# A change to a kernel

A Trainium2 kernel in raw Bass. Each change is traced through the code before it is run; then its result is given, and at the end why.

## The inputs

The reference program's inputs, by name, type and shape:

~~~text
L0_attn_hidden_states: float32 [2, 512, 512]
L0_attn_w_qa: float32 [512, 192]
L0_attn_g_qa: float32 [192]
L0_attn_w_qb: float32 [192, 6144]
L0_attn_w_kva: float32 [512, 128]
L0_attn_g_kva: float32 [64]
L0_attn_w_kvb: float32 [64, 8192]
L0_attn_w_o: float32 [4096, 512]
L0_ffn_lora_A: float32 [8, 16, 512]
L0_ffn_lora_B: float32 [8, 512, 16]
L0_ffn_W: float32 [512, 512]
L0_ffn_bias: float32 [512]
L0_ffn_lora_weights: float32 [8]
L0_c: float32 [2, 512]
L0_wmod: float32 [512, 3072]
~~~

## The kernel

This version passes the check below. Parts that the changes do not touch are left out, as marked.

~~~python
from contextlib import ExitStack
import numpy as np
import concourse.bass as bass
from concourse import mybir
B, S, H = 2, 512, 512
NH = 32
QR, KVR, RD, ND, VD = 192, 64, 64, 128, 128
P = 128
QT = S // P
TT = B * QT
HC = H // P
QRB = QR - P
PAIRS = NH // 2
UNITS = 2 * B
TILES = UNITS * QT
LW = 2 * P + P
WQ_COLS = 2 * P + KVR
WO_COLS = P + H
SCALING = (ND + RD) ** -0.5
EPS_LN, EPS_RMS = 1e-5, 1e-6
SHIFT_A, SCALE_A, GATE_A, SHIFT_B, SCALE_B, GATE_B = range(6)
LEAD_LOAD_WQ = 36
LEAD_ABSORB = 29
LEAD_SPLIT = 29
LEAD_Q = 24
LEAD_Q_RAW = 23
LEAD_Q_COS = 22
LEAD_ROPE = 22
LEAD_Q_HI = 21
LEAD_Q_LO = 20
LEAD_S = 18
LEAD_EXP = 17
LEAD_NORM = 16
LEAD_T = 15
LEAD_LOW = 14
LEAD_LOAD_WO = 13
LEAD_PV = 11
LEAD_X = 10
LEAD_X_HI = 9
LEAD_X_LO = 8
LEAD_VO = 1
OUT_SLOTS = (5, 6, 7, 9, 10, 11, 13, 14)
RAMP = 3
def build(nc, x, w_lat, g_lat_q, g_lat_k, wq_pack, rope_pack, wo_pack, lora_a, lora_b, lora_w,
# ... lines 45 to 47 left out
    ALU = mybir.AluOpType
    ACT = mybir.ActivationFunctionType
    AX_X = mybir.AxisListType.X
# ... lines 51 to 54 left out
    with ctx:
        def sb(name, shape, dt=fp32, where=ctx):
            return where.enter_context(nc.sbuf_tensor(name, shape, dt))
        def sem(name):
            return ctx.enter_context(nc.semaphore(name))
        xs = sb("xs", [P, TT, H])
        acc = sb("acc", [P, TT, H])
        h_t = sb("h_t", [P, B, HC, S])
        ident = sb("ident", [P, P])
# ... lines 64 to 67 left out
        gates = sb("gates", [P, 2, B, H])
        modc = sb("modc", [P, 4, HC, B])
        stats = sb("stats", [P, TT, 6])
        mv = sb("mv", [P, TT, 2])
        sd = sb("sd", [P, TT])
        rs = sb("rs", [P, TT])
        w_eff = sb("w_eff", [P, HC, H])
        bias_b = sb("bias_b", [P, H])
# ... lines 76 to 80 left out
        qb_hi = sb("qb_hi", [P, B, S], f32r)
        qb_lo = sb("qb_lo", [P, B, S], f32r)
        first = ExitStack()
        wm = sb("wm", [P, 3, HC, H], where=first)
        w_l = sb("w_l", [P, HC, LW], where=first)
        tok = sb("tok", [P, TT, LW], where=first)
        kp = sb("kp", [P, TT, P], where=first)
        c_col = sb("c_col", [P, HC, B], where=first)
        e_col = sb("e_col", [P, HC, B], where=first)
        s_col = sb("s_col", [P, HC, B], where=first)
        s_bc = sb("s_bc", [P, HC, B, P], where=first)
        first.close()
        pt_hi = sb("pt_hi", [P, 2, QT, S], f32r)
        pt_lo = sb("pt_lo", [P, 2, QT, S], f32r)
        x_low = sb("x_low", [P, B, S])
        x_f = sb("x_f", [P, B, S])
        x_hi = sb("x_hi", [P, B, S], f32r)
        x_lo = sb("x_lo", [P, B, S], f32r)
        m_hi = sb("m_hi", [P, H], f32r)
        m_lo = sb("m_lo", [P, H], f32r)
# ... lines 101 to 108 left out
        wh = sb("wh", [P, 2, 2, P], f32r)
        wl = sb("wl", [P, 2, P], f32r)
        wo_in = sb("wo_in", [P, 2, WO_COLS])
        one = sb("one", [P, 1])
        neg_max = sb("neg_max", [P, 4])
        row_sum = sb("row_sum", [P, 4])
        row_rec = sb("row_rec", [P, 4])
        gate_abs = sb("gate_abs", [P, 2, B, H])
        lora_a_sb = sb("lora_a_sb", [P, H])
        lora_b_sb = sb("lora_b_sb", [P, H])
        lora_w_sb = sb("lora_w_sb", [P, 1])
        ssq = sb("ssq", [P, TT, 2])
        nrm = sb("nrm", [P, TT, 2])
        junk = gate_abs[:, :, :, :].rearrange("p k b (h n) -> p (k b h) n", h=2)
        k_rot = sb("k_rot", [P, QT, RD])
        ps = [ctx.enter_context(nc.psum_tensor(f"ps{i}", [P, S], fp32)) for i in range(8)]
        s_bank, t_bank = ps[0:2], ps[2:4]
        pv_bank = ps[4:6]
        out_bank = ps[6]
        q_bank = ps[7]
        ld_x = [sem(f"ld_x{b}") for b in range(B)]
        ld_ident, ld_c, ld_wl, ld_small, ld_lora = (sem(n) for n in ("ld_ident", "ld_c", "ld_wl", "ld_small", "ld_lora"))
        ld_mod = [sem(f"ld_mod{i}") for i in range(6)]
# ... lines 132 to 134 left out
        e_ready, silu_ready, silu_bc, modc_done, modc_ready = (
            sem(n) for n in ("e_ready", "silu_ready", "silu_bc", "modc_done", "modc_ready"))
# ... lines 137 to 139 left out
        kq_ready, kq_turned, kqt_hi, kqt_lo, kc_ready = (sem(n) for n in ("kq_ready", "kq_turned", "kqt_hi", "kqt_lo", "kc_ready"))
        gate_done, gate_copied, gates_ready, lora_b_ready, lora_done, w_eff_ready = (
            sem(n) for n in ("gate_done", "gate_copied", "gates_ready", "lora_b_ready", "lora_done", "w_eff_ready"))
        acc_zero, res_ready, ffn_done, y_biased, y_gated, y_ready = (
            sem(n) for n in ("acc_zero", "res_ready", "ffn_done", "y_biased", "y_gated", "y_ready"))
        xn2_ready, xt2_done, ht2_ready, var2_ready, sd2_ready = (
            sem(n) for n in ("xn2_ready", "xt2_done", "ht2_ready", "var2_ready", "sd2_ready"))
        absorbed, w_copied, wh_done, wl_ready, wb_ready, rot_clear = (
            sem(n) for n in ("absorbed", "w_copied", "wh_done", "wl_ready", "wb_ready", "rot_clear"))
        q_done, q_raw_ready, q_cos_ready, q_rotated, q_added, q_hi_ready, q_lo_ready = (
# ... lines 150 to 152 left out
        t_done, t_hi_ready, t_lo_ready, pv_done, x_low_ready, x_ready, x_hi_ready, x_lo_ready = (
            sem(n) for n in ("t_done", "t_hi_ready", "t_lo_ready", "pv_done", "x_low_ready", "x_ready", "x_hi_ready",
                             "x_lo_ready"))
        vo_done, m_hi_ready, m_lo_ready, o_done, o_added = (
            sem(n) for n in ("vo_done", "m_hi_ready", "m_lo_ready", "o_done", "o_added"))
        block = ctx.enter_context(nc.Block())
        def item(it, slot, lead, per_step=TILES):
            ahead, local = divmod(slot + lead, per_step)
            step = it + ahead
            if isinstance(step, int) and not 0 <= step < PAIRS:
                return None
            return step, local
        def wait_count(eng, semaphore, count):
            if not isinstance(count, int) or count > 0:
                eng.wait_ge(semaphore, count)
        def run_steps(eng, step):
            for it in range(-RAMP, 0):
                step(it)
            with eng.Fori(0, PAIRS - RAMP) as it:
                step(it)
            for it in range(PAIRS - RAMP, PAIRS):
                step(it)
        def unit_of(tile):
            return tile // QT, tile % QT
        def head_batch(u):
            return divmod(u, B)
        def half(hl):
            return slice(hl * KVR, (hl + 1) * KVR)
        def on_scalar(tile):
            return tile % QT == QT - 1
# ... lines 183 to 187 left out
        def _(sp):
            sp.dma_start(ident[:, :], ident_in).then_inc(ld_ident, 16)
            sp.dma_start(xs[:, 0:QT, :], x_v[:, 0]).then_inc(ld_x[0], 16)
            sp.dma_start(c_col[:, :, :], c_t.rearrange("(c p) b -> p c b", p=P)).then_inc(ld_c, 16)
            sp.dma_start(wm[:, 0], w_mod_v[SCALE_A]).then_inc(ld_mod[SCALE_A], 16)
            sp.dma_start(wm[:, 1], w_mod_v[SHIFT_A]).then_inc(ld_mod[SHIFT_A], 16)
            sp.dma_start(w_l[:, :, :], w_lat.rearrange("(c p) n -> p c n", p=P)).then_inc(ld_wl, 16)
            sp.dma_start(xs[:, QT:TT, :], x_v[:, 1]).then_inc(ld_x[1], 16)
            sp.dma_start(ropek[:, :, :, :], rope_k).then_inc(ld_small, 16)
            sp.dma_start(ropeq[:, :, :], rope_q).then_inc(ld_small, 16)
            sp.dma_start(gq[:, :], g_lat_q).then_inc(ld_small, 16)
            sp.dma_start(gk[:, :], g_lat_k.partition_broadcast(P)).then_inc(ld_small, 16)
            sp.dma_start(bias_b[:, :], bias.partition_broadcast(P)).then_inc(ld_small, 16)
            sp.dma_start(wm[:, 2], w_mod_v[SCALE_B]).then_inc(ld_mod[SCALE_B], 16)
            sp.dma_start(lora_a_sb[:, :], lora_a).then_inc(ld_lora, 16)
            sp.dma_start(lora_b_sb[:, :], lora_b).then_inc(ld_lora, 16)
            sp.dma_start(lora_w_sb[:, :], lora_w).then_inc(ld_lora, 16)
            sp.dma_start(w_eff[:, :, :], w_ffn_t.rearrange("(c p) n -> p c n", p=P)).then_inc(ld_lora, 16)
            for buf, section in ((0, SHIFT_B), (1, GATE_A), (2, GATE_B)):
                sp.wait_ge(mod_used[buf], 1)
                sp.dma_start(wm[:, buf], w_mod_v[section]).then_inc(ld_mod[section], 16)
            def step(it):
                for slot in range(TILES):
                    at = item(it, slot, LEAD_LOAD_WQ)
                    if at and at[1] == 0:
                        g, _ = at
                        wait_count(sp, wl_ready, 2 * g)
                        wait_count(sp, wb_ready, 2 * g)
                        sp.dma_start(wq_in[:, :, :], wq_pack[g]).then_inc(ld_wq, 16)
                        for ab in range(2):
                            sp.dma_start(w_f[:, :, ab, KVR:P], rope_pack[g][:, :, ab]).then_inc(ld_wq, 16)
                    at = item(it, slot, LEAD_LOAD_WO)
                    if at and at[1] == 0:
                        g, _ = at
                        wait_count(sp, vo_done, g)
                        sp.dma_start(wo_in[:, :, :], wo_pack[g]).then_inc(ld_wo, 16)
                    at = item(it, slot, LEAD_Q_RAW)
                    if at and at[1] % QT == 0:
                        g, tile = at
                        n = UNITS * g + tile // QT
                        sp.wait_ge(q_raw_ready, n + 1)
                        sp.dma_start(q_rot[64:96, :], q_raw[96:128, :]).then_inc(rot_moved, 16)
                        sp.dma_start(q_rot[96:128, :], q_raw[64:96, :]).then_inc(rot_moved, 16)
            sp.wait_ge(rot_clear, 1)
            run_steps(sp, step)
            for tt in range(TT):
                sp.wait_ge(y_ready, tt + 1)
                sp.dma_start(out_v[:, tt, :], acc[:, tt, :]).then_inc(stored, 16)
            sp.wait_ge(stored, 16 * TT)
        @block.tensor
        def _(pe):
            mm = nc.tensor.matmul
            def turn_x(b, ready, count, done, banks):
                pe.wait_ge(ready, count)
                for c in range(HC):
                    for t in range(QT):
                        last = nc.tensor.transpose(banks[c][:, t * P:(t + 1) * P],
                                                   acc[:, QT * b + t, c * P:(c + 1) * P], ident[:, :])
                    last.then_inc(done, 1)
            def mod_columns(bank, place, buf, section):
                pe.wait_ge(ld_mod[section], 16)
                for n in range(HC):
                    col = (place * HC + n) * B
                    for k in range(HC):
                        last = mm(bank[:, col:col + B], wm[:, buf, k, n * P:(n + 1) * P], s_col[:, k, :],
                                  start=(k == 0), stop=(k == HC - 1))
                last.then_inc(mod_used[buf], 1)
# ... lines 255 to 275 left out
                        src = kp[:, tt, :] if j == 0 else tok[:, tt, (j - 1) * P:j * P]
                        last = nc.tensor.transpose(ps[QT * b + j][:, t * P:(t + 1) * P], src, ident[:, :])
                    last.then_inc(kq_turned, 1)
            mod_columns(ps[3], 0, 2, SCALE_B)
            mod_columns(ps[3], 1, 0, SHIFT_B)
            pe.wait_ge(silu_bc, 1)
            pe.wait_ge(kqt_lo, 3)
            for buf, section, kind in ((1, GATE_A, 0), (2, GATE_B, 1)):
                pe.wait_ge(ld_mod[section], 16)
                for b in range(B):
                    bank = (ps[0], ps[1], ps[2], ps[7])[2 * kind + b]
                    for k in range(HC):
                        last = mm(bank[:, :], s_bc[:, k, b, :], wm[:, buf, k, :], start=(k == 0), stop=(k == HC - 1))
                    last.then_inc(gate_done, 1)
            pe.wait_ge(lora_b_ready, 1)
            pe.wait_ge(kqt_lo, 6)
            pe.wait_ge(modc_ready, 2)
            for c in range(HC):
                mm(ps[3 + c][:, :], lora_a_sb[:, c * P:(c + 1) * P], lora_b_sb[:, :],
                   start=True, stop=True).then_inc(lora_done, 1)
            pe.wait_ge(gate_copied, 2 * 2 * B)
            pe.wait_ge(w_eff_ready, HC)
            pe.wait_ge(kc_ready, B)
            pe.nop().then_inc(o_done, TT)
            def step(it):
                for slot in range(TILES):
                    at = item(it, slot, LEAD_T)
                    if at:
                        g, tile = at
                        n = TILES * g + tile
# ... lines 306 to 369 left out
                                      start=(t == 0 and j == 0), stop=(t == QT - 1 and j == QT - 1))
                        if t == QT - 1:
                            last.then_inc(pv_done, 1)
                    if slot in OUT_SLOTS and item(it, slot, 0):
                        m = OUT_SLOTS.index(slot)
                        b, t = divmod(m, QT)
                        if m == 0:
                            pe.wait_ge(m_lo_ready, it + 1)
                        else:
                            pe.wait_ge(o_added, TT + TT * it + m)
                        if t == 0:
                            pe.wait_ge(x_hi_ready, B * it + b + 1)
                            pe.wait_ge(x_lo_ready, B * it + b + 1)
                        cols = slice(t * P, (t + 1) * P)
                        mm(out_bank[:, :], x_lo[:, b, cols], m_hi[:, :], start=True, stop=False)
                        mm(out_bank[:, :], x_hi[:, b, cols], m_lo[:, :], start=False, stop=False)
                        mm(out_bank[:, :], x_hi[:, b, cols], m_hi[:, :], start=False, stop=True).then_inc(o_done, 1)
                    for hl in range(2):
                        at = item(it, slot, LEAD_VO - 2 * hl)
                        if at and at[1] == 0:
                            g, _ = at
                            if hl == 0:
                                pe.wait_ge(ld_wo, 16 * (g + 1))
                                pe.wait_ge(o_added, TT + TT * g)
                            last = mm(out_bank[:, :], wo_in[:, hl, 0:P], wo_in[:, hl, P:WO_COLS],
                                      start=(hl == 0), stop=(hl == 1))
                            if hl == 1:
                                last.then_inc(vo_done, 1)
            run_steps(pe, step)
            for b in range(B):
                if b:
                    pe.wait_ge(ht2_ready, HC * b)
                turn_x(b, xn2_ready, QT * (b + 1), xt2_done, ps[0:4])
                pe.wait_ge(ht2_ready, HC * (b + 1))
                if b == 0:
                    pe.wait_ge(o_added, TT + TT * PAIRS)
                for t in range(QT):
                    n = QT * b + t
                    if n >= 4:
                        pe.wait_ge(y_biased, n - 3)
                    for c in range(HC):
                        last = mm(ps[4 + n % 4][:, :], h_t[:, b, c, t * P:(t + 1) * P], w_eff[:, c, :],
                                  start=(c == 0), stop=(c == HC - 1))
                    last.then_inc(ffn_done, 1)
        @block.vector
        def _(dve):
            v = nc.vector
            chain = [0]
            def link(ins):
                chain[0] += 1
                ins.then_inc(ve, 1)
                dve.wait_ge(ve, chain[0])
# ... lines 422 to 436 left out
            def modulate(b, c, bank, turned, count, kind, done):
                dve.wait_ge(turned, count)
                v.tensor_scalar(h_t[:, b, c, :], bank[:, :], modc[:, 2 * kind, c, b:b + 1],
                                modc[:, 2 * kind + 1, c, b:b + 1], ALU.mult, ALU.add).then_inc(done, 1)
# ... lines 441 to 486 left out
            for b in range(B):
# ... lines 488 to 490 left out
                for j, (hi, lo) in enumerate(((qa_hi, qa_lo), (qb_hi, qb_lo))):
                    dve.wait_ge(kqt_hi, 3 * b + 2 + j)
                    v.scalar_tensor_tensor(lo[:, b, :], ps[QT * b + 1 + j][:, :], gq[:, j:j + 1],
                                           hi[:, b, :].bitcast(fp32), ALU.mult, ALU.subtract).then_inc(kqt_lo, 1)
            dve.wait_ge(mod_used[0], 2)
            v.tensor_scalar(modc[:, 2], ps[3][:, 0:HC * B].rearrange("p (n b) -> p n b", b=B), 1.0, None, ALU.add)
            link(v.tensor_copy(modc[:, 3], ps[3][:, HC * B:2 * HC * B].rearrange("p (n b) -> p n b", b=B)))
            v.nop().then_inc(modc_ready, 1)
            dve.wait_ge(ld_lora, 16 * 4)
            v.tensor_scalar(lora_b_sb[:, :], lora_b_sb[:, :], lora_w_sb[:, 0:1], 2.0, ALU.mult,
                            ALU.mult).then_inc(lora_b_ready, 1)
            for c in range(HC):
                dve.wait_ge(lora_done, c + 1)
                v.tensor_tensor(w_eff[:, c, :], ps[3 + c][:, :], w_eff[:, c, :], ALU.add).then_inc(w_eff_ready, 1)
            v.nop().then_inc(o_added, TT)
            def step(it):
                for slot in range(TILES):
                    at = item(it, slot, LEAD_LOW)
                    if at:
                        g, tile = at
                        u, t = unit_of(tile)
                        dve.wait_ge(t_hi_ready, TILES * g + tile + 1)
                        v.tensor_tensor(pt_lo[:, u % 2, :, t * P:(t + 1) * P],
                                        t_bank[tile % 2][:, :].rearrange("p (j q) -> p j q", q=P),
                                        pt_hi[:, u % 2, :, t * P:(t + 1) * P].bitcast(fp32),
                                        ALU.subtract).then_inc(t_lo_ready, 1)
                    if slot - 1 in OUT_SLOTS and item(it, slot, 0):
                        m = OUT_SLOTS.index(slot - 1)
                        dve.wait_ge(o_done, TT + TT * it + m + 1)
                        if m == 0 and isinstance(it, int):
                            dve.wait_ge(acc_zero, 1)
                        v.tensor_tensor(acc[:, m, :], out_bank[:, :], acc[:, m, :], ALU.add).then_inc(o_added, 1)
                    at = item(it, slot, LEAD_EXP)
                    if at:
                        g, tile = at
                        dve.wait_ge(exp_done, TILES * g + tile + 1)
                        v.reciprocal(row_rec[:, tile % 4:tile % 4 + 1],
                                     row_sum[:, tile % 4:tile % 4 + 1]).then_inc(rec_ready, 1)
                    at = item(it, slot, LEAD_S)
                    if at:
                        g, tile = at
                        dve.wait_ge(s_done, TILES * g + tile + 1)
                        v.reduce_max(neg_max[:, tile % 4:tile % 4 + 1], s_bank[tile % 2][:, :], AX_X,
                                     negate=True).then_inc(max_ready, 1)
                    at = item(it, slot, LEAD_Q_COS)
                    if at and at[1] % QT == 0:
                        g, tile = at
                        n = UNITS * g + tile // QT
                        dve.wait_ge(q_raw_ready, n + 1)
                        wait_count(dve, q_hi_ready, n)
                        wait_count(dve, q_lo_ready, n)
                        v.tensor_tensor(q_f[:, :], q_bank[:, :], ropeq[:, 0, :], ALU.mult).then_inc(q_cos_ready, 1)
                    at = item(it, slot, LEAD_X)
                    if at and at[1] % QT == QT - 1:
                        g, tile = at
                        u, _ = unit_of(tile)
                        hl, b = head_batch(u)
                        dve.wait_ge(x_low_ready, UNITS * g + u + 1)
                        if hl == 0:
                            wait_count(dve, x_lo_ready, B * (g - 1) + b + 1)
                        v.tensor_tensor(x_f[half(hl), b, :], pv_bank[u % 2][0:KVR, :], x_low[half(hl), b, :],
                                        ALU.add).then_inc(x_ready, 1)
                    at = item(it, slot, LEAD_VO - 4)
                    if at and at[1] == 0:
                        g, _ = at
                        dve.wait_ge(m_hi_ready, g + 1)
                        v.tensor_tensor(m_lo[:, :], out_bank[:, :], m_hi[:, :].bitcast(fp32),
                                        ALU.subtract).then_inc(m_lo_ready, 1)
                    for hl in range(2):
                        at = item(it, slot, LEAD_SPLIT - 1 - 4 * hl)
                        if at and at[1] == 0:
                            g, _ = at
                            dve.wait_ge(wh_done, 2 * g + hl + 1)
                            v.tensor_tensor(wh[QRB:P, hl, 1, :], w_f[QRB:P, hl, 1, :],
                                            wh[QRB:P, hl, 1, :].bitcast(fp32), ALU.subtract).then_inc(wb_ready, 1)
            run_steps(dve, step)
            dve.wait_ge(o_added, TT + TT * PAIRS)
            dve.wait_ge(gates_ready, 2 * B)
            for b in range(B):
                for tt in range(QT * b, QT * b + QT):
                    last = v.tensor_tensor(acc[:, tt, :], acc[:, tt, :], gates[:, 0, b, :], ALU.mult)
                link(last)
                for tt in range(QT * b, QT * b + QT):
                    last = v.tensor_tensor(xs[:, tt, :], xs[:, tt, :], acc[:, tt, :], ALU.add)
                link(last)
                layer_norm(b, var2_ready, sd2_ready, xn2_ready)
                for c in range(2):
                    modulate(b, c, ps[c], xt2_done, HC * b + c + 1, 1, ht2_ready)
            for tt in range(TT):
                dve.wait_ge(ffn_done, tt + 1)
                v.tensor_tensor(acc[:, tt, :], ps[4 + tt % 4][:, :], bias_b[:, :], ALU.add).then_inc(y_biased, 1)
                if tt:
                    dve.wait_ge(y_gated, tt)
                    v.tensor_tensor(acc[:, tt - 1, :], acc[:, tt - 1, :], xs[:, tt - 1, :], ALU.add).then_inc(y_ready, 1)
            dve.wait_ge(y_gated, TT)
            v.tensor_tensor(acc[:, TT - 1, :], acc[:, TT - 1, :], xs[:, TT - 1, :], ALU.add).then_inc(y_ready, 1)
        @block.scalar
        def _(act):
            a = nc.scalar
            def modulate(b, c, bank, turned, count, kind, done):
                act.wait_ge(turned, count)
                a.activation(h_t[:, b, c, :], bank[:, :], ACT.Identity, scale=modc[:, 2 * kind, c, b:b + 1],
                             bias=modc[:, 2 * kind + 1, c, b:b + 1]).then_inc(done, 1)
            act.wait_ge(ld_c, 16)
            a.activation(e_col[:, :, :], c_col[:, :, :], ACT.Exp, scale=-1.0).then_inc(e_ready, 1)
# ... lines 596 to 613 left out
            for b in range(B):
                act.wait_ge(kq_turned, 3 * b + 1)
                a.activation(kt_hi[:, b, :], ps[QT * b][:, :], ACT.Copy).then_inc(kqt_hi, 1)
                for j, hi in enumerate((qa_hi, qb_hi)):
                    act.wait_ge(kq_turned, 3 * b + 2 + j)
                    a.activation(hi[:, b, :], ps[QT * b + 1 + j][:, :], ACT.Identity,
                                 scale=gq[:, j:j + 1]).then_inc(kqt_hi, 1)
            for kind in range(2):
                for b in range(B):
                    act.wait_ge(gate_done, 2 * kind + b + 1)
                    bank = (ps[0], ps[1], ps[2], ps[7])[2 * kind + b]
                    a.activation(gates[:, kind, b, :], bank[:, :], ACT.Copy).then_inc(gate_copied, 1)
                    a.activation(gate_abs[:, kind, b, :], bank[:, :], ACT.Abs).then_inc(gate_copied, 1)
            def step(it):
                for slot in range(TILES):
                    at = item(it, slot, LEAD_EXP)
                    if at:
                        g, tile = at
                        n = TILES * g + tile
                        r = tile % 4
                        act.wait_ge(max_ready, n + 1)
                        wait_count(act, t_done, n - 3)
                        a.activation(probs[:, r, :], s_bank[tile % 2][:, :], ACT.Exp, bias=neg_max[:, r:r + 1],
                                     accum_out=row_sum[:, r:r + 1]).then_inc(exp_done, 1)
# ... lines 638 to 691 left out
                    if at and at[1] % QT == 0:
                        g, tile = at
                        u, _ = unit_of(tile)
                        n = UNITS * g + u
                        act.wait_ge(q_added, n + 1)
                        wait_count(act, s_done, QT * (n - 1))
                        a.activation(q_hi[:, u % 2, :], q_f[:, :], ACT.Copy).then_inc(q_hi_ready, 1)
            run_steps(act, step)
            for b in range(B):
                act.wait_ge(var2_ready, b + 1)
                a.activation(sd[:, QT * b:QT * b + QT], sd[:, QT * b:QT * b + QT], ACT.Sqrt).then_inc(sd2_ready, 1)
                for c in range(2, HC):
                    modulate(b, c, ps[c], xt2_done, HC * b + c + 1, 1, ht2_ready)
        @block.gpsimd
        def _(pool):
            gp = nc.gpsimd
            chain = [0]
            def link(ins):
                chain[0] += 1
                ins.then_inc(pool_step, 1)
                pool.wait_ge(pool_step, chain[0])
            link(gp.memset(one[:, :], 1.0))
            gp.memset(q_rot[:, :], 0.0).then_inc(rot_clear, 1)
            for kind in range(2):
                for b in range(B):
                    pool.wait_ge(gate_copied, 2 * (2 * kind + b + 1))
                    gate, mag = gates[:, kind, b, :], gate_abs[:, kind, b, :]
                    gp.tensor_scalar(mag, mag, 0.25, None, ALU.max)
                    link(gp.tensor_scalar(gate, gate, 0.0, None, ALU.is_ge))
                    link(gp.tensor_scalar(gate, gate, 2.0, -1.0, ALU.mult, ALU.add))
                    gp.tensor_tensor(gate, gate, mag, ALU.mult).then_inc(gates_ready, 1)
            pool.wait_ge(xt_done, TT)
            gp.memset(acc[:, :, :], 0.0).then_inc(acc_zero, 1)
            def step(it):
                for slot in range(TILES):
                    at = item(it, slot, LEAD_EXP)
                    if at and not on_scalar(at[1]):
                        g, tile = at
                        r = tile % 4
                        pool.wait_ge(rec_ready, TILES * g + tile + 1)
                        gp.tensor_tensor(probs[:, r, :], probs[:, r, :],
                                         row_rec[:, r:r + 1].broadcast_to((P, S)), ALU.mult).then_inc(normed, 1)
                    at = item(it, slot, LEAD_ROPE)
                    if at and at[1] % QT == 0:
                        g, tile = at
                        n = UNITS * g + tile // QT
                        pool.wait_ge(rot_moved, 32 * (n + 1))
                        gp.tensor_tensor(q_rot[:, :], q_rot[:, :], ropeq[:, 1, :],
                                         ALU.mult).then_inc(q_rotated, 1)
                        pool.wait_ge(q_rotated, n + 1)
                        pool.wait_ge(q_cos_ready, n + 1)
                        gp.tensor_tensor(q_f[:, :], q_f[:, :], q_rot[:, :],
                                         ALU.add).then_inc(q_added, 1)
                    at = item(it, slot, LEAD_Q_LO)
                    if at and at[1] % QT == 0:
                        g, tile = at
                        u, _ = unit_of(tile)
                        pool.wait_ge(q_hi_ready, UNITS * g + u + 1)
                        gp.tensor_tensor(q_lo[:, u % 2, :], q_f[:, :], q_hi[:, u % 2, :].bitcast(fp32),
                                         ALU.subtract).then_inc(q_lo_ready, 1)
                    at = item(it, slot, LEAD_X_LO)
                    if at and at[1] % QT == QT - 1 and at[1] // QT >= B:
                        g, tile = at
                        b = tile // QT % B
                        pool.wait_ge(x_hi_ready, B * g + b + 1)
                        gp.tensor_tensor(x_lo[:, b, :], x_f[:, b, :], x_hi[:, b, :].bitcast(fp32),
                                         ALU.subtract).then_inc(x_lo_ready, 1)
                    for hl in range(2):
                        at = item(it, slot, LEAD_SPLIT - 4 * hl)
                        if at and at[1] == 0:
                            g, _ = at
                            if hl == 0:
                                pool.wait_ge(w_copied, g + 1)
                                pool.wait_ge(ld_wq, 48 * (g + 1))
                            wait_count(pool, q_done, UNITS * (g - 1) + 2 * hl + 2)
                            gp.tensor_tensor(wh[:, hl, :, :].rearrange("p a c -> p (a c)"),
                                             w_f[:, hl, :, :].rearrange("p a c -> p (a c)"),
                                             one[:, :].broadcast_to((P, 2 * P)), ALU.mult).then_inc(wh_done, 1)
                            pool.wait_ge(wh_done, 2 * g + hl + 1)
                            gp.tensor_tensor(wl[:, hl, :], w_f[:, hl, 0, :], wh[:, hl, 0, :].bitcast(fp32),
                                             ALU.subtract).then_inc(wl_ready, 1)
            run_steps(pool, step)
            for tt in range(TT):
                pool.wait_ge(y_biased, tt + 1)
                gp.tensor_tensor(acc[:, tt, :], acc[:, tt, :], gates[:, 1, tt // QT, :], ALU.mult).then_inc(y_gated, 1)
def rope_tables():
    exponent = np.arange(0, RD, 2, dtype=np.float32) / np.float32(RD)
    inv_freq = np.float32(1.0) / np.power(10000.0, exponent.astype(np.float64)).astype(np.float32)
# ... lines 780 to 787 left out
def kernel(**inputs):
# ... lines 789 to 800 left out
    def pairs(t):
        return t.reshape(PAIRS, 2, *t.shape[1:]).swapaxes(1, 2)
# ... lines 803 to 807 left out
    arrays = {
        "x": a["attn_hidden_states"],
        "w_lat": np.concatenate([w_qa, w_qa[:, P:], a["attn_w_kva"]], 1),
        "g_lat_q": np.stack([g_qa[:P], np.tile(g_qa[P:], 2)], 1),
# ... lines 812 to 828 left out
    args = [nc.dram_tensor(name, value.shape, mybir.dt.from_np(value.dtype), kind="ExternalInput").ap()
            for name, value in arrays.items()]
    out = nc.dram_tensor("out", (B, S, H), mybir.dt.float32, kind="ExternalOutput").ap()
# ... lines 832 to 834 left out
~~~

## The check

Each version is built for the chip and then run in the instruction-level simulator with its race detector on. The run must end, and the outputs must be finite and agree with the reference within bounds. A version can fail by a data race, a semaphore race, a deadlock, NaN or inf, wrong values, a read of memory that it has not written, or a refusal by the build. The simulator fills memory that was never written with NaN and refuses most reads of bytes that still belong to an earlier tile. The race detector takes semaphore waits and drains, with what follows from them, as order. Queue order serves between TensorE's matmuls and transposes, except in the row-tile case below; on another engine it does not order a compute instruction's write after an earlier compute instruction's read, whatever the distance. It also counts as data races, when nothing orders them, two engines on one PSUM bank and 32-partition quadrant, reads included; two matmuls from different row tiles of one tiling mode into one bank and quadrant; and two Pool instructions in which different Q7 cores both read or both write the same 16 partitions, the cores being counted from each operand's start partition. A wait on an engine's compute instruction covers its earlier compute instructions. Most reads of SBUF or PSUM bytes last written under another tensor's name are refused, padding included.

## Change 1, to the kernel above

~~~diff
--- before.py
+++ after.py
@@ -81,14 +81,15 @@
         qb_hi = sb("qb_hi", [P, B, S], f32r)
         qb_lo = sb("qb_lo", [P, B, S], f32r)
         first = ExitStack()
-        wm = sb("wm", [P, 3, HC, H], where=first)
         w_l = sb("w_l", [P, HC, LW], where=first)
         tok = sb("tok", [P, TT, LW], where=first)
         kp = sb("kp", [P, TT, P], where=first)
         c_col = sb("c_col", [P, HC, B], where=first)
         e_col = sb("e_col", [P, HC, B], where=first)
         s_col = sb("s_col", [P, HC, B], where=first)
-        s_bc = sb("s_bc", [P, HC, B, P], where=first)
+        spare = 3 * QT * S - (HC * LW + TT * LW + TT * P + 3 * HC * B)
+        sb("spare", [P, spare], where=first)
+        wm = sb("wm", [P, 3, HC, H], where=first)
         first.close()
         pt_hi = sb("pt_hi", [P, 2, QT, S], f32r)
         pt_lo = sb("pt_lo", [P, 2, QT, S], f32r)
@@ -109,6 +110,7 @@
         wh = sb("wh", [P, 2, 2, P], f32r)
         wl = sb("wl", [P, 2, P], f32r)
         wo_in = sb("wo_in", [P, 2, WO_COLS])
+        s_bc = sb("s_bc", [P, HC, B, P])
         one = sb("one", [P, 1])
         neg_max = sb("neg_max", [P, 4])
         row_sum = sb("row_sum", [P, 4])
@@ -119,6 +121,7 @@
         lora_w_sb = sb("lora_w_sb", [P, 1])
         ssq = sb("ssq", [P, TT, 2])
         nrm = sb("nrm", [P, TT, 2])
+        gate_bias = gate_abs[:, 0]
         junk = gate_abs[:, :, :, :].rearrange("p k b (h n) -> p (k b h) n", h=2)
         k_rot = sb("k_rot", [P, QT, RD])
         ps = [ctx.enter_context(nc.psum_tensor(f"ps{i}", [P, S], fp32)) for i in range(8)]
@@ -140,10 +143,10 @@
         kq_ready, kq_turned, kqt_hi, kqt_lo, kc_ready = (sem(n) for n in ("kq_ready", "kq_turned", "kqt_hi", "kqt_lo", "kc_ready"))
         gate_done, gate_copied, gates_ready, lora_b_ready, lora_done, w_eff_ready = (
             sem(n) for n in ("gate_done", "gate_copied", "gates_ready", "lora_b_ready", "lora_done", "w_eff_ready"))
-        acc_zero, res_ready, ffn_done, y_biased, y_gated, y_ready = (
-            sem(n) for n in ("acc_zero", "res_ready", "ffn_done", "y_biased", "y_gated", "y_ready"))
-        xn2_ready, xt2_done, ht2_ready, var2_ready, sd2_ready = (
-            sem(n) for n in ("xn2_ready", "xt2_done", "ht2_ready", "var2_ready", "sd2_ready"))
+        acc_zero, att_gated, res_ready, xb_ready, ffn_done, y_gated, y_ready = (
+            sem(n) for n in ("acc_zero", "att_gated", "res_ready", "xb_ready", "ffn_done", "y_gated", "y_ready"))
+        xn2_ready, xt2_done, ht2_ready, var2_ready, sd2_ready, rs2_ready = (
+            sem(n) for n in ("xn2_ready", "xt2_done", "ht2_ready", "var2_ready", "sd2_ready", "rs2_ready"))
         absorbed, w_copied, wh_done, wl_ready, wb_ready, rot_clear = (
             sem(n) for n in ("absorbed", "w_copied", "wh_done", "wl_ready", "wb_ready", "rot_clear"))
         q_done, q_raw_ready, q_cos_ready, q_rotated, q_added, q_hi_ready, q_lo_ready = (
@@ -172,6 +175,14 @@
                 step(it)
             for it in range(PAIRS - RAMP, PAIRS):
                 step(it)
+        def last_out_bank(tt):
+            return (ps[6], ps[0])[tt % 2]
+        def turn_banks(tt):
+            return (ps[1:3], ps[4:6])[tt % 2]
+        def ffn_bank(tt):
+            return (ps[3], ps[7])[tt % 2]
+        def gate_bank(i):
+            return (ps[4], ps[5], ps[6], ps[4])[i]
         def unit_of(tile):
             return tile // QT, tile % QT
         def head_batch(u):
@@ -276,29 +287,51 @@
                         src = kp[:, tt, :] if j == 0 else tok[:, tt, (j - 1) * P:j * P]
                         last = nc.tensor.transpose(ps[QT * b + j][:, t * P:(t + 1) * P], src, ident[:, :])
                     last.then_inc(kq_turned, 1)
-            mod_columns(ps[3], 0, 2, SCALE_B)
-            mod_columns(ps[3], 1, 0, SHIFT_B)
-            pe.wait_ge(silu_bc, 1)
-            pe.wait_ge(kqt_lo, 3)
-            for buf, section, kind in ((1, GATE_A, 0), (2, GATE_B, 1)):
-                pe.wait_ge(ld_mod[section], 16)
-                for b in range(B):
-                    bank = (ps[0], ps[1], ps[2], ps[7])[2 * kind + b]
-                    for k in range(HC):
-                        last = mm(bank[:, :], s_bc[:, k, b, :], wm[:, buf, k, :], start=(k == 0), stop=(k == HC - 1))
-                    last.then_inc(gate_done, 1)
-            pe.wait_ge(lora_b_ready, 1)
+                if b == 0:
+                    mod_columns(ps[3], 0, 2, SCALE_B)
+                    mod_columns(ps[3], 1, 0, SHIFT_B)
             pe.wait_ge(kqt_lo, 6)
             pe.wait_ge(modc_ready, 2)
-            for c in range(HC):
-                mm(ps[3 + c][:, :], lora_a_sb[:, c * P:(c + 1) * P], lora_b_sb[:, :],
-                   start=True, stop=True).then_inc(lora_done, 1)
-            pe.wait_ge(gate_copied, 2 * 2 * B)
-            pe.wait_ge(w_eff_ready, HC)
             pe.wait_ge(kc_ready, B)
             pe.nop().then_inc(o_done, TT)
+            def project(it, m, bank):
+                b, t = divmod(m, QT)
+                if m == 0:
+                    pe.wait_ge(m_lo_ready, it + 1)
+                if t == 0:
+                    pe.wait_ge(x_hi_ready, B * it + b + 1)
+                    pe.wait_ge(x_lo_ready, B * it + b + 1)
+                cols = slice(t * P, (t + 1) * P)
+                mm(bank[:, :], x_lo[:, b, cols], m_hi[:, :], start=True, stop=False)
+                mm(bank[:, :], x_hi[:, b, cols], m_lo[:, :], start=False, stop=False)
+                mm(bank[:, :], x_hi[:, b, cols], m_hi[:, :], start=False, stop=True).then_inc(o_done, 1)
+            def ramp_work(it, slot):
+                if it == -2 and slot >= TILES // 2:
+                    i, k0 = (slot - TILES // 2) // 2, slot % 2 * (HC // 2)
+                    kind, b = divmod(i, B)
+                    if k0 == 0:
+                        pe.wait_ge(ld_mod[(GATE_A, GATE_B)[kind]], 16)
+                        pe.wait_ge(silu_bc, 1)
+                        if i == 3:
+                            pe.wait_ge(gate_copied, 2)
+                    for k in range(k0, k0 + HC // 2):
+                        last = mm(gate_bank(i)[:, :], s_bc[:, k, b, :], wm[:, 1 + kind, k, :],
+                                  start=(k == 0), stop=(k == HC - 1))
+                    if k0:
+                        last.then_inc(gate_done, 1)
+                if it == -1 and slot % 2 == 0 and slot < 2 * HC:
+                    c = slot // 2
+                    pe.wait_ge(lora_b_ready, 1)
+                    if c == 0:
+                        pe.wait_ge(gate_copied, 2 * 2 * B)
+                    else:
+                        pe.wait_ge(w_eff_ready, c)
+                    mm(out_bank[:, :], lora_a_sb[:, c * P:(c + 1) * P], lora_b_sb[:, :],
+                       start=True, stop=True).then_inc(lora_done, 1)
             def step(it):
                 for slot in range(TILES):
+                    if isinstance(it, int):
+                        ramp_work(it, slot)
                     at = item(it, slot, LEAD_T)
                     if at:
                         g, tile = at
@@ -370,20 +403,11 @@
                                       start=(t == 0 and j == 0), stop=(t == QT - 1 and j == QT - 1))
                         if t == QT - 1:
                             last.then_inc(pv_done, 1)
-                    if slot in OUT_SLOTS and item(it, slot, 0):
+                    if slot in OUT_SLOTS and item(it, slot, 0) and not (isinstance(it, int) and it == PAIRS - 1):
                         m = OUT_SLOTS.index(slot)
-                        b, t = divmod(m, QT)
-                        if m == 0:
-                            pe.wait_ge(m_lo_ready, it + 1)
-                        else:
+                        if m:
                             pe.wait_ge(o_added, TT + TT * it + m)
-                        if t == 0:
-                            pe.wait_ge(x_hi_ready, B * it + b + 1)
-                            pe.wait_ge(x_lo_ready, B * it + b + 1)
-                        cols = slice(t * P, (t + 1) * P)
-                        mm(out_bank[:, :], x_lo[:, b, cols], m_hi[:, :], start=True, stop=False)
-                        mm(out_bank[:, :], x_hi[:, b, cols], m_lo[:, :], start=False, stop=False)
-                        mm(out_bank[:, :], x_hi[:, b, cols], m_hi[:, :], start=False, stop=True).then_inc(o_done, 1)
+                        project(it, m, out_bank)
                     for hl in range(2):
                         at = item(it, slot, LEAD_VO - 2 * hl)
                         if at and at[1] == 0:
@@ -396,19 +420,31 @@
                             if hl == 1:
                                 last.then_inc(vo_done, 1)
             run_steps(pe, step)
-            for b in range(B):
-                if b:
-                    pe.wait_ge(ht2_ready, HC * b)
-                turn_x(b, xn2_ready, QT * (b + 1), xt2_done, ps[0:4])
-                pe.wait_ge(ht2_ready, HC * (b + 1))
-                if b == 0:
-                    pe.wait_ge(o_added, TT + TT * PAIRS)
-                for t in range(QT):
-                    n = QT * b + t
-                    if n >= 4:
-                        pe.wait_ge(y_biased, n - 3)
+            for k in range(TT + 4):
+                if k < TT:
+                    if k >= 2:
+                        pe.wait_ge(o_added, TT + TT * (PAIRS - 1) + k - 1)
+                    project(PAIRS - 1, k, last_out_bank(k))
+                if 0 <= k - 3 < TT:
+                    tt = k - 3
+                    pe.wait_ge(xn2_ready, tt + 1)
+                    if tt >= 2:
+                        pe.wait_ge(ht2_ready, HC * (tt - 1))
                     for c in range(HC):
-                        last = mm(ps[4 + n % 4][:, :], h_t[:, b, c, t * P:(t + 1) * P], w_eff[:, c, :],
+                        last = nc.tensor.transpose(turn_banks(tt)[c // 2][:, c % 2 * P:(c % 2 + 1) * P],
+                                                   acc[:, tt, c * P:(c + 1) * P], ident[:, :])
+                        if c % 2:
+                            last.then_inc(xt2_done, 1)
+                if 0 <= k - 4 < TT:
+                    tt = k - 4
+                    b, t = divmod(tt, QT)
+                    pe.wait_ge(ht2_ready, HC * (tt + 1))
+                    if tt == 0:
+                        pe.wait_ge(w_eff_ready, HC)
+                    if tt >= 2:
+                        pe.wait_ge(y_gated, tt - 1)
+                    for c in range(HC):
+                        last = mm(ffn_bank(tt)[:, :], h_t[:, b, c, t * P:(t + 1) * P], w_eff[:, c, :],
                                   start=(c == 0), stop=(c == HC - 1))
                     last.then_inc(ffn_done, 1)
         @block.vector
@@ -499,12 +535,13 @@
             dve.wait_ge(ld_lora, 16 * 4)
             v.tensor_scalar(lora_b_sb[:, :], lora_b_sb[:, :], lora_w_sb[:, 0:1], 2.0, ALU.mult,
                             ALU.mult).then_inc(lora_b_ready, 1)
-            for c in range(HC):
-                dve.wait_ge(lora_done, c + 1)
-                v.tensor_tensor(w_eff[:, c, :], ps[3 + c][:, :], w_eff[:, c, :], ALU.add).then_inc(w_eff_ready, 1)
             v.nop().then_inc(o_added, TT)
             def step(it):
                 for slot in range(TILES):
+                    if isinstance(it, int) and it == -1 and slot % 2 == 1 and slot < 2 * HC:
+                        c = slot // 2
+                        dve.wait_ge(lora_done, c + 1)
+                        v.tensor_tensor(w_eff[:, c, :], out_bank[:, :], w_eff[:, c, :], ALU.add).then_inc(w_eff_ready, 1)
                     at = item(it, slot, LEAD_LOW)
                     if at:
                         g, tile = at
@@ -514,7 +551,7 @@
                                         t_bank[tile % 2][:, :].rearrange("p (j q) -> p j q", q=P),
                                         pt_hi[:, u % 2, :, t * P:(t + 1) * P].bitcast(fp32),
                                         ALU.subtract).then_inc(t_lo_ready, 1)
-                    if slot - 1 in OUT_SLOTS and item(it, slot, 0):
+                    if slot - 1 in OUT_SLOTS and item(it, slot, 0) and not (isinstance(it, int) and it == PAIRS - 1):
                         m = OUT_SLOTS.index(slot - 1)
                         dve.wait_ge(o_done, TT + TT * it + m + 1)
                         if m == 0 and isinstance(it, int):
@@ -564,26 +601,43 @@
                             v.tensor_tensor(wh[QRB:P, hl, 1, :], w_f[QRB:P, hl, 1, :],
                                             wh[QRB:P, hl, 1, :].bitcast(fp32), ALU.subtract).then_inc(wb_ready, 1)
             run_steps(dve, step)
-            dve.wait_ge(o_added, TT + TT * PAIRS)
-            dve.wait_ge(gates_ready, 2 * B)
-            for b in range(B):
-                for tt in range(QT * b, QT * b + QT):
-                    last = v.tensor_tensor(acc[:, tt, :], acc[:, tt, :], gates[:, 0, b, :], ALU.mult)
-                link(last)
-                for tt in range(QT * b, QT * b + QT):
-                    last = v.tensor_tensor(xs[:, tt, :], xs[:, tt, :], acc[:, tt, :], ALU.add)
-                link(last)
-                layer_norm(b, var2_ready, sd2_ready, xn2_ready)
-                for c in range(2):
-                    modulate(b, c, ps[c], xt2_done, HC * b + c + 1, 1, ht2_ready)
-            for tt in range(TT):
-                dve.wait_ge(ffn_done, tt + 1)
-                v.tensor_tensor(acc[:, tt, :], ps[4 + tt % 4][:, :], bias_b[:, :], ALU.add).then_inc(y_biased, 1)
-                if tt:
-                    dve.wait_ge(y_gated, tt)
-                    v.tensor_tensor(acc[:, tt - 1, :], acc[:, tt - 1, :], xs[:, tt - 1, :], ALU.add).then_inc(y_ready, 1)
-            dve.wait_ge(y_gated, TT)
-            v.tensor_tensor(acc[:, TT - 1, :], acc[:, TT - 1, :], xs[:, TT - 1, :], ALU.add).then_inc(y_ready, 1)
+            for k in range(TT + 5):
+                if k < TT:
+                    tt = k
+                    dve.wait_ge(o_done, TT + TT * (PAIRS - 1) + tt + 1)
+                    if tt == 0:
+                        dve.wait_ge(gates_ready, 1)
+                    v.tensor_tensor(acc[:, tt, :], last_out_bank(tt)[:, :], acc[:, tt, :], ALU.add).then_inc(o_added, 1)
+                    dve.wait_ge(o_added, TT + TT * (PAIRS - 1) + tt + 1)
+                    v.tensor_tensor(acc[:, tt, :], acc[:, tt, :], gates[:, 0, tt // QT, :],
+                                    ALU.mult).then_inc(att_gated, 1)
+                if 0 <= k - 1 < TT:
+                    tt = k - 1
+                    dve.wait_ge(res_ready, tt + 1)
+                    link(v.bn_stats(stats[:, tt, :], xs[:, tt, :]))
+                    link(v.bn_aggr(mv[:, tt, :], stats[:, tt, :]))
+                    v.tensor_scalar(sd[:, tt:tt + 1], mv[:, tt, 1:2], EPS_LN, None, ALU.add).then_inc(var2_ready, 1)
+                if 0 <= k - 3 < TT:
+                    tt = k - 3
+                    b, t = divmod(tt, QT)
+                    dve.wait_ge(xt2_done, 2 * tt + 1)
+                    for c in range(HC // 2):
+                        v.tensor_scalar(h_t[:, b, c, t * P:(t + 1) * P], turn_banks(tt)[0][:, c * P:(c + 1) * P],
+                                        modc[:, 2, c, b:b + 1], modc[:, 3, c, b:b + 1],
+                                        ALU.mult, ALU.add).then_inc(ht2_ready, 1)
+                if 0 <= k - 1 < TT:
+                    tt = k - 1
+                    dve.wait_ge(sd2_ready, tt + 1)
+                    link(v.reciprocal(rs[:, tt:tt + 1], sd[:, tt:tt + 1]))
+                    v.scalar_tensor_tensor(sd[:, tt:tt + 1], mv[:, tt, 0:1], -1.0, rs[:, tt:tt + 1],
+                                           ALU.mult, ALU.mult).then_inc(rs2_ready, 1)
+                if 0 <= k - 5 < TT:
+                    tt = k - 5
+                    dve.wait_ge(ffn_done, tt + 1)
+                    if tt == 0:
+                        dve.wait_ge(gates_ready, 2)
+                    v.tensor_tensor(acc[:, tt, :], ffn_bank(tt)[:, :], gates[:, 1, tt // QT, :],
+                                    ALU.mult).then_inc(y_gated, 1)
         @block.scalar
         def _(act):
             a = nc.scalar
@@ -618,14 +672,15 @@
                     act.wait_ge(kq_turned, 3 * b + 2 + j)
                     a.activation(hi[:, b, :], ps[QT * b + 1 + j][:, :], ACT.Identity,
                                  scale=gq[:, j:j + 1]).then_inc(kqt_hi, 1)
-            for kind in range(2):
-                for b in range(B):
-                    act.wait_ge(gate_done, 2 * kind + b + 1)
-                    bank = (ps[0], ps[1], ps[2], ps[7])[2 * kind + b]
-                    a.activation(gates[:, kind, b, :], bank[:, :], ACT.Copy).then_inc(gate_copied, 1)
-                    a.activation(gate_abs[:, kind, b, :], bank[:, :], ACT.Abs).then_inc(gate_copied, 1)
             def step(it):
                 for slot in range(TILES):
+                    if isinstance(it, int) and it < 0:
+                        i, odd = divmod(TILES * (it + 2) + slot - TILES // 2 - 2, 2)
+                        if 0 <= i < 2 * B and not odd:
+                            act.wait_ge(gate_done, i + 1)
+                            gate, mag = gates[:, i // B, i % B, :], gate_abs[:, i // B, i % B, :]
+                            a.activation(gate, gate_bank(i)[:, :], ACT.Copy).then_inc(gate_copied, 1)
+                            a.activation(mag, gate_bank(i)[:, :], ACT.Abs).then_inc(gate_copied, 1)
                     at = item(it, slot, LEAD_EXP)
                     if at:
                         g, tile = at
@@ -697,11 +752,22 @@
                         wait_count(act, s_done, QT * (n - 1))
                         a.activation(q_hi[:, u % 2, :], q_f[:, :], ACT.Copy).then_inc(q_hi_ready, 1)
             run_steps(act, step)
-            for b in range(B):
-                act.wait_ge(var2_ready, b + 1)
-                a.activation(sd[:, QT * b:QT * b + QT], sd[:, QT * b:QT * b + QT], ACT.Sqrt).then_inc(sd2_ready, 1)
-                for c in range(2, HC):
-                    modulate(b, c, ps[c], xt2_done, HC * b + c + 1, 1, ht2_ready)
+            for k in range(TT + 2):
+                if k < TT:
+                    act.wait_ge(var2_ready, k + 1)
+                    a.activation(sd[:, k:k + 1], sd[:, k:k + 1], ACT.Sqrt).then_inc(sd2_ready, 1)
+                if 0 <= k - 2 < TT:
+                    tt = k - 2
+                    b, t = divmod(tt, QT)
+                    act.wait_ge(xt2_done, 2 * tt + 2)
+                    for c in range(HC // 2, HC):
+                        a.activation(h_t[:, b, c, t * P:(t + 1) * P], turn_banks(tt)[1][:, (c - 2) * P:(c - 1) * P],
+                                     ACT.Identity, scale=modc[:, 2, c, b:b + 1],
+                                     bias=modc[:, 3, c, b:b + 1]).then_inc(ht2_ready, 1)
+                if k < TT:
+                    act.wait_ge(rs2_ready, k + 1)
+                    a.activation(acc[:, k, :], xs[:, k, :], ACT.Identity, scale=rs[:, k:k + 1],
+                                 bias=sd[:, k:k + 1]).then_inc(xn2_ready, 1)
         @block.gpsimd
         def _(pool):
             gp = nc.gpsimd
@@ -712,14 +778,6 @@
                 pool.wait_ge(pool_step, chain[0])
             link(gp.memset(one[:, :], 1.0))
             gp.memset(q_rot[:, :], 0.0).then_inc(rot_clear, 1)
-            for kind in range(2):
-                for b in range(B):
-                    pool.wait_ge(gate_copied, 2 * (2 * kind + b + 1))
-                    gate, mag = gates[:, kind, b, :], gate_abs[:, kind, b, :]
-                    gp.tensor_scalar(mag, mag, 0.25, None, ALU.max)
-                    link(gp.tensor_scalar(gate, gate, 0.0, None, ALU.is_ge))
-                    link(gp.tensor_scalar(gate, gate, 2.0, -1.0, ALU.mult, ALU.add))
-                    gp.tensor_tensor(gate, gate, mag, ALU.mult).then_inc(gates_ready, 1)
             pool.wait_ge(xt_done, TT)
             gp.memset(acc[:, :, :], 0.0).then_inc(acc_zero, 1)
             def step(it):
@@ -771,9 +829,32 @@
                             gp.tensor_tensor(wl[:, hl, :], w_f[:, hl, 0, :], wh[:, hl, 0, :].bitcast(fp32),
                                              ALU.subtract).then_inc(wl_ready, 1)
             run_steps(pool, step)
-            for tt in range(TT):
-                pool.wait_ge(y_biased, tt + 1)
-                gp.tensor_tensor(acc[:, tt, :], acc[:, tt, :], gates[:, 1, tt // QT, :], ALU.mult).then_inc(y_gated, 1)
+            pool.wait_ge(gate_copied, 2 * 2 * B)
+            for kind in range(2):
+                gate, mag = (t[:, kind, :, :].rearrange("p b n -> p (b n)") for t in (gates, gate_abs))
+                gp.tensor_scalar(mag, mag, 0.25, None, ALU.max)
+                link(gp.tensor_scalar(gate, gate, 0.0, None, ALU.is_ge))
+                link(gp.tensor_scalar(gate, gate, 2.0, -1.0, ALU.mult, ALU.add))
+                gp.tensor_tensor(gate, gate, mag, ALU.mult).then_inc(gates_ready, 1)
+            pool.wait_ge(gates_ready, 2)
+            pool.wait_ge(ld_small, 16 * 5)
+            for b in range(B):
+                last = gp.tensor_tensor(gate_bias[:, b, :], gates[:, 1, b, :], bias_b[:, :], ALU.mult)
+            link(last)
+            for k in range(TT + 6):
+                if k < TT:
+                    pool.wait_ge(att_gated, k + 1)
+                    gp.tensor_tensor(xs[:, k, :], xs[:, k, :], acc[:, k, :], ALU.add).then_inc(res_ready, 1)
+                if 0 <= k - 3 < TT:
+                    tt = k - 3
+                    pool.wait_ge(xn2_ready, tt + 1)
+                    gp.tensor_tensor(xs[:, tt, :], xs[:, tt, :], gate_bias[:, tt // QT, :],
+                                     ALU.add).then_inc(xb_ready, 1)
+                if 0 <= k - 6 < TT:
+                    tt = k - 6
+                    pool.wait_ge(y_gated, tt + 1)
+                    pool.wait_ge(xb_ready, tt + 1)
+                    gp.tensor_tensor(acc[:, tt, :], acc[:, tt, :], xs[:, tt, :], ALU.add).then_inc(y_ready, 1)
 def rope_tables():
     exponent = np.arange(0, RD, 2, dtype=np.float32) / np.float32(RD)
     inv_freq = np.float32(1.0) / np.power(10000.0, exponent.astype(np.float64)).astype(np.float32)
~~~

### Trace

1. Hunks in order.
 - SBUF: `wm` moves to the end of the `first` stack behind a `spare` filler; `s_bc` becomes permanent; `gate_bias` is a view of `gate_abs[:, 0]`.
 - Semaphores: `att_gated`, `xb_ready`, `rs2_ready` are new; `y_biased` goes. Bank helpers give ps[6]/ps[0] for the last projections, ps[1:3]/ps[4:6] for turns, ps[3]/ps[7] for the FFN, ps[4], ps[5], ps[6], ps[4] for gates.
 - PE: the SCALE_B/SHIFT_B columns move to after b = 0; gate and LoRA matmuls move into `ramp_work`; the last pair's projections leave `step`; the tail goes per tile.
 - DVE: the `w_eff` adds move to it = -1; the tail goes per tile.
 - ACT: gate copies move into the ramp; it now writes normalised rows and modulates c = 2, 3 per tile.
 - Pool: gate arithmetic moves after the steps; it does the residual, gate*bias and final adds.

2. SBUF overlap. HC*LW = 1536, TT*LW = 3072, TT*P = 1024, 3*HC*B = 24, so `spare` = 6144 - 5656 = 488 floats and `wm` starts at float 6144. Buffer 0 lies on `pt_lo[:, 1]`, buffer 1 on `x_low` and `x_f`, buffer 2 on `x_hi` and `x_lo`. Can those be written while the gate matmuls read `wm`? The gates run in it = -2, slots 8 to 15. The first PV is tile 0 at slot 5 of it = -1. `x_f` waits `x_low_ready`, which follows `pv_done`, a later PE increment. The order holds. The permanent growth is 4 KiB; several allocations are left out, so no total can be formed.

3. Gate schedule. PE does i = 0 at slots 8, 9, up to i = 3 at 14, 15. ACT's index is `TILES * (it + 2) + slot - 10`: i = 0, 1, 2 at slots 10, 12, 14 of it = -2, and i = 3 at slot 0 of it = -1. i = 3 reuses ps[4] after `pe.wait_ge(gate_copied, 2)`, both copies of i = 0. PE then waits `gate_copied` 8 before LoRA c = 0, so ps[4:7] are drained before the first PV. `silu_bc` and `ld_mod` are still awaited. The absorb bank is left out.

4. LoRA. PE writes ps[6] at slots 0, 2, 4, 6 and DVE reads it at 1, 3, 5, 7; c > 0 waits `w_eff_ready` c. VO for pair 0 writes ps[6] at slot 15 behind `o_added >= TT`, which the early nop already meets. Is the read of c = 3 ordered before it? The probability and transpose waits of the intervening slots should carry a later DVE instruction, but those PE lines are left out. The verdict does not rest on this place.

5. Removed waits. `lora_b_ready` and `gate_copied` return in `ramp_work`; `w_eff_ready >= HC` returns in the tail at tt = 0; `kqt_lo >= 6` and `modc_ready >= 2` remain. DVE reads ps[3] after `mod_used[0]` reaches 2, the moved columns. What ps[3] held just before is left out.

6. Pool gates. `gate_copied` 8 comes first; each `link` covers the earlier max. `gate_bias` overwrites `gate_abs[:, 0]` after `gates_ready` 2, so its reader has ended, and `ld_small` 80 covers `bias_b`. These operands are all in SBUF, which Pool can reach.

7. Tail projections. k = 0 writes ps[6] after `m_lo_ready` 16. k = 1 writes ps[0], last read by exp of tile 254 in it = 14; k = 0 waited on `x_hi_ready` 31, after it on the producing side. k = 2 waits `o_added` 129, the add of tile 0. Each bank is drained before reuse.

8. Row statistics. Pool's `res_ready` leads to DVE's `var2_ready`, ACT's `sd2_ready`, DVE's `rs2_ready` and then ACT's write of `acc[:, k, :]`. Pool's read of that row precedes `res_ready`, so the overwrite is ordered. `xb` waits `xn2_ready`, after ACT read `xs`. No hazard in this chain.

9. Tail deadlock? At DVE trip k the needs are PE trip k (projection, transposes of tile k-3) and ACT up to sqrt k-1. PE trip k needs `xn2_ready` k-2, from ACT trip k-3, which needs DVE's `rs2_ready` k-2 from DVE trip k-2. ACT trip k-1's sqrt needs only earlier modulations and `rs2_ready` k-1, from DVE trip k-1. All point backwards; the last trips (PE 11, DVE 12, Pool 13) reach tt = 7. It terminates.

10. `ht2_ready` counts two engines: DVE adds 2 per tile (c = 0, 1) and ACT adds 2 (c = 2, 3). PE waits `pe.wait_ge(ht2_ready, HC * (tt + 1))` before the FFN of tile tt. Can it be met without ACT's half? PE trip k = 4 transposes tile 1 first, then waits for 4 on behalf of tile 0. DVE tile 0 gives 2; DVE tile 1, allowed by `xt2_done` 3, gives 2 more. That totals 4 with no ACT increment.

11. Does anything order ACT's tile 0 before DVE's tile 1? ACT modulates tile 0 in trip 2, after sqrt 2 and before row 2 is normalised. PE's transposes of tile 1 wait `xn2_ready` 2, from ACT trip 1. DVE trip 3 waits `sd2_ready` 3, sqrt 2, which ACT issues before that modulation. DVE trip 4 waits `o_done` for tile 4 (no ACT wait on PE beyond those), `res_ready` 4 (Pool trip 3, whose residual add precedes its own `xn2_ready` wait), then `xt2_done` 3. None covers ACT's two increments.

12. Middle trip k = 7: the wait is for 16, tiles 0 to 3. DVE tiles 0 to 4 give 10 and ACT tiles 0 to 2 give 6, again 16. `xn2_ready` 5 covers ACT only through tile 2. The looseness repeats for tt = 0 to 6. At tt = 7 (k = 11) there is no further tile, so 32 needs everyone. The turn wait `HC * (tt - 1)` is sound: for tile k-3, `xn2_ready` already implies ACT's tile k-5.

13. Consequence: with the wait met early, the FFN could read `h_t` c = 2, 3 before ACT writes them. Timing makes ACT very likely to be first, since DVE has much work between; the values would then be right. The increments nevertheless remain unordered, and different sets can satisfy one wait.

14. Weighing. The gate ramp, the overlap and the tail chain close as far as printed; the VO write in step 4 rests on unseen lines. The mixed count of `ht2_ready` is structural and stands in fully printed lines. The forecast is a semaphore race at the FFN wait, ahead of the data race on `h_t` that it implies.

Verdict before the run: it fails with a semaphore race (chance of passing: 15 in 100).

### Result

The version failed with a semaphore race.

~~~text
SemaphoreRace: DVE (I-2746) increments semaphore 157:ht2_ready from 4 to 5 and is not ordered after PE (I-1769)'s wait for it >= 4, which can be met by Activation (I-3572) (incremented it to 3), Activation (I-3573) (incremented it to 4) and also by Activation (I-3572) (incremented it to 3) and this update: on hardware the wait may pass after either.
~~~

## Trying a fix

Steps 10 and 11 found it: PE (I-1769) waits for `ht2_ready` (157) >= 4, met by Activation's I-3572 and I-3573 or by I-3572 and DVE's I-2746. The repair needs one count per engine; both PE waits then ask each engine's half.

~~~diff
--- before.py
+++ after.py
@@ -146,6 +146,6 @@
         acc_zero, att_gated, res_ready, xb_ready, ffn_done, y_gated, y_ready = (
             sem(n) for n in ("acc_zero", "att_gated", "res_ready", "xb_ready", "ffn_done", "y_gated", "y_ready"))
-        xn2_ready, xt2_done, ht2_ready, var2_ready, sd2_ready, rs2_ready = (
-            sem(n) for n in ("xn2_ready", "xt2_done", "ht2_ready", "var2_ready", "sd2_ready", "rs2_ready"))
+        xn2_ready, xt2_done, ht2_ready, ht2_act_ready, var2_ready, sd2_ready, rs2_ready = (
+            sem(n) for n in ("xn2_ready", "xt2_done", "ht2_ready", "ht2_act_ready", "var2_ready", "sd2_ready", "rs2_ready"))
         absorbed, w_copied, wh_done, wl_ready, wb_ready, rot_clear = (
             sem(n) for n in ("absorbed", "w_copied", "wh_done", "wl_ready", "wb_ready", "rot_clear"))
@@ -430,5 +430,6 @@
                     pe.wait_ge(xn2_ready, tt + 1)
                     if tt >= 2:
-                        pe.wait_ge(ht2_ready, HC * (tt - 1))
+                        pe.wait_ge(ht2_ready, HC // 2 * (tt - 1))
+                        pe.wait_ge(ht2_act_ready, HC // 2 * (tt - 1))
                     for c in range(HC):
                         last = nc.tensor.transpose(turn_banks(tt)[c // 2][:, c % 2 * P:(c % 2 + 1) * P],
@@ -439,5 +440,6 @@
                     tt = k - 4
                     b, t = divmod(tt, QT)
-                    pe.wait_ge(ht2_ready, HC * (tt + 1))
+                    pe.wait_ge(ht2_ready, HC // 2 * (tt + 1))
+                    pe.wait_ge(ht2_act_ready, HC // 2 * (tt + 1))
                     if tt == 0:
                         pe.wait_ge(w_eff_ready, HC)
@@ -764,5 +766,5 @@
                         a.activation(h_t[:, b, c, t * P:(t + 1) * P], turn_banks(tt)[1][:, (c - 2) * P:(c - 1) * P],
                                      ACT.Identity, scale=modc[:, 2, c, b:b + 1],
-                                     bias=modc[:, 3, c, b:b + 1]).then_inc(ht2_ready, 1)
+                                     bias=modc[:, 3, c, b:b + 1]).then_inc(ht2_act_ready, 1)
                 if k < TT:
                     act.wait_ge(rs2_ready, k + 1)
~~~

Each semaphore now has one engine's increments in order, two per tile, so a later tile's increment follows those the wait counted, and the FFN cannot start without ACT's half. The count costs one more semaphore. The waits stay acyclic: ACT's modulation of tile k-4 needs only DVE trip k-1. The remaining risk is a later fault in the tail that the stop concealed; its printed bank and row reuse appears ordered. Chance of passing: 88 in 100.

The patched version passed the check.

The run confirms that the split counts cure the race and bring no deadlock; the patched version was not run on a chip. Nothing of the change is given up. At the turn wait the new `ht2_act_ready` line adds no order, since `xn2_ready` already covers that half. The forecast's "needs only DVE trip k-1" is false: ACT also waits `xt2_done`, raised in PE trip k-1, which still points backwards.

## Why change 1 failed

The rule: a wait that different sets of increments can meet is a race, unless the uncounted increment is ordered after the wait or after those counted. The old kernel also mixed both engines in `ht2_ready`, but PE waited for `HC * (b + 1)` before the next batch's `turn_x`.

A chip could be harmed (not run): the Trainium skill says the engines run independently and order only through semaphores, so PE could read `h_t` before ACT writes c = 2 or 3.

The trace in hindsight. Step 9's "needs only" is false, though its conclusion holds: ACT trip k-1's sqrt also waits `var2_ready` k, which DVE raises earlier in its own trip k. Its list of DVE trip k's needs also leaves out `res_ready` k, from Pool trip k-1, which points backwards too. Step 11's parenthesis passes over PE's wait for `x_hi_ready` 32 at k = 4, whose increments stand in left-out lines; the message bears its conclusion out. Step 10 decided it, with step 11. Step 10's set, four from DVE and none from ACT, differs from the message's three from DVE plus one from ACT; step 11 supports both. Recounted: k = 7 gives 10 + 6 = 16, and the turn wait is covered through `xn2_ready`, as step 12 says. Step 13's timing remark was a guess; the run did have ACT reach 4 first. Steps 3, 4 and 5 left places to unseen lines; the patched version keeps those lines, and the check found no fault there. The data race on `h_t` that step 14 infers is removed in the patched version by the same waits.

To carry over. When a batch loop becomes a per-tile pipeline, recheck any semaphore that two engines raise: if the next tile's work is released before the wait on this tile, one engine's later increments can stand in for the other's missing ones.
